# A change to a kernel

A Trainium2 kernel in raw Bass. Each change is traced through the code before it is run; then its result is given, and at the end why.

## The inputs

From the reference program:

~~~python
kernel_name = 'mk_conv_seq_d4_conv_nchw512_24daa1'
~~~

The reference program's inputs, by name, type and shape:

~~~text
x: float32 [2, 512, 32, 32]
L0_conv_bn1_g: float32 [512]
L0_conv_bn1_b: float32 [512]
L0_conv_bn2_g: float32 [512]
L0_conv_bn2_b: float32 [512]
L0_conv_qw: float32 [8, 64, 64]
L0_conv_kw: float32 [8, 64, 64]
L0_conv_vw: float32 [8, 64, 64]
L0_conv_out_w: float32 [512, 512]
L0_conv_out_b: float32 [512]
L0_conv_off_dw_w: float32 [64, 1, 6, 6]
L0_conv_off_dw_b: float32 [64]
L0_conv_off_pw_w: float32 [2, 64]
L0_conv_cpb_w1: float32 [2, 128]
L0_conv_cpb_b1: float32 [128]
L0_conv_cpb_w2: float32 [128, 128]
L0_conv_cpb_b2: float32 [128]
L0_conv_cpb_w3: float32 [128, 1]
L0_conv_cpb_b3: float32 [1]
L0_conv_mlp_w1: float32 [2048, 512]
L0_conv_mlp_b1: float32 [2048]
L0_conv_mlp_w2: float32 [512, 2048]
L0_conv_mlp_b2: float32 [512]
L1_conv_dw_w: float32 [256, 1, 3, 3]
L1_conv_dw_b: float32 [256]
L1_conv_pw_w: float32 [512, 256, 1, 1]
L1_conv_pw_b: float32 [512]
L1_conv_off_w: float32 [18, 512, 3, 3]
L1_conv_off_b: float32 [18]
L1_conv_dc_w: float32 [512, 512, 3, 3]
L1_conv_dc_b: float32 [512]
L1_conv_ln_g: float32 [512]
L1_conv_ln_b: float32 [512]
L1_conv_a_dw_w: float32 [256, 1, 3, 3]
L1_conv_a_dw_b: float32 [256]
L1_conv_a_pw_w: float32 [512, 256, 1, 1]
L1_conv_a_pw_b: float32 [512]
L2_conv_wq: float32 [64, 512]
L2_conv_bq: float32 [64]
L2_conv_wk: float32 [64, 512]
L2_conv_bk: float32 [64]
L2_conv_wv: float32 [512, 512]
L2_conv_bv: float32 [512]
L2_conv_gamma: float32 [1]
L3_conv_gn_scale: float32 [512]
L3_conv_gn_bias: float32 [512]
L3_conv_W_qkv: float32 [512, 1536]
L3_conv_b_qkv: float32 [1536]
L3_conv_W_out: float32 [512, 512]
L3_conv_b_out: float32 [512]
~~~

## The kernel

This version passes the check below. Parts that the changes do not touch are left out, as marked.

~~~python
from contextlib import ExitStack
import math
import numpy as np
import concourse.bass as bass
from concourse import mybir
F32 = mybir.dt.float32
F32R = mybir.dt.float32r
BF16 = mybir.dt.bfloat16
I32 = mybir.dt.int32
U32 = mybir.dt.uint32
ALU = mybir.AluOpType
ACT = mybir.ActivationFunctionType
AX = mybir.AxisListType
P = 128
B, C, H, W = 2, 512, 32, 32
HW = H * W
TOK = B * HW
CT = C // P
NF = 512
NT = TOK // NF
# ... lines 21 to 26 stand in the diff
    def __init__(self, nc, stack, tag):
        self.nc, self.stack, self.tag = nc, stack, tag
    def sb(self, name, shape, dt=F32, side=None):
        return self.stack.enter_context(self.nc.sbuf_tensor(f"{self.tag}_{name}", shape, dt, side=side))
    def ps(self, name, shape):
        return self.stack.enter_context(self.nc.psum_tensor(f"{self.tag}_{name}", shape, F32))
    def sem(self, name):
        sem = self.stack.enter_context(self.nc.semaphore(f"{self.tag}_{name}"))
        self.used.append(sem)
        return sem
# ... lines 37 to 45 left out
def layer0_sampling(nc, d, g):
    with ExitStack() as stack:
        s = Scope(nc, stack, "smp")
        Q, KBD, VBD, POS, PX, W1P = g["Q"], g["KBD"], g["VBD"], g["POS"], g["POSX"], g["W1P"]
        vec, ident = g["vec"], g["ident"]
        V = g["V"]
# ... lines 52 to 55 left out
        PR = H + 4
# ... lines 57 to 62 left out
        VG = s.sb("vgrid", [P, 2, PAIRS * 2 * NJ])
# ... lines 64 to 71 left out
        pk = s.ps("pk", [P, PAIRS, NJ])
# ... lines 73 to 78 left out
        grid, hx_a, hx_ready, hy_a, hy_ready, sm_ready = (s.sem("grid"), s.sem("hx_a"), s.sem("hx_ready"),
                                                          s.sem("hy_a"), s.sem("hy_ready"), s.sem("sm_ready"))
        xt_mm, xt_ready = s.sem("xt_mm"), s.sem("xt_ready")
# ... lines 82 to 94 stand in the diff
        NQ = CT * NT
        @block.sync
        def _(sp):
            sp.dma_start(vec[:], d["vec"]).then_inc(small_in, 16)
# ... lines 99 to 103 left out
            for gh in range(2):
                rows = slice(gh * DH, gh * DH + DH)
                for tile, name in ((QW, "qwT"), (KW, "kwT")):
                    sp.dma_start(tile[rows, :, gh * DH:gh * DH + DH],
                                 d[name].rearrange("(t a) c o -> a c t o", a=2)[gh]).then_inc(w_in, 16)
# ... lines 109 to 114 stand in the diff
            pool.memset(KW[:], 0.0).then_inc(zeroed, 1)
            pool.memset(QP[:], 0.0).then_inc(zeroed, 1)
            pool.memset(KBD[:], 0.0)
# ... lines 118 to 173 left out
        def _(act):
# ... lines 175 to 183 left out
            act.activation(OFG.rearrange("p (a j) -> p a j", j=NJ),
                           OFF[:].rearrange("p (a y) x -> p a (y x)", y=9)[:, :, 0:NJ], ACT.Gelu,
                           bias=V("off_dw_b")).then_inc(gelu_done, 1)
# ... lines 187 to 192 left out
            act.activation(HX[:], GP[:, 0, :], ACT.Abs, bias=V("neg_px")).then_inc(hx_a, 1)
            act.wait_ge(hx_a, 1)
            act.activation(HX[:], HX[:], ACT.Relu, bias=1.0, scale=-1.0).then_inc(hx_ready, 1)
            for c in range(HW // P):
                if c == 1:
                    act.wait_ge(pos_step, 5)
                    act.activation(U[1], U[0], ACT.Abs).then_inc(pos_abs, 1)
                    act.wait_ge(pos_abs, 1)
                    act.activation(U[1], U[1], ACT.Ln, bias=1.0).then_inc(pos_ln, 1)
                    act.activation(U[0], U[0], ACT.Sign).then_inc(pos_sgn, 1)
                if c >= 2:
                    act.wait_ge(sm_ready, c - 1)
                act.activation(HYA[:, c % 2, :], GP[:, 1, :], ACT.Abs, bias=V("neg_py", c)).then_inc(hy_a, 1)
# ... lines 206 to 209 left out
        def _(v):
# ... lines 211 to 218 left out
            for xy in range(2):
                for gh in range(2):
                    r = slice(gh * DH, gh * DH + DH)
                    v.tensor_copy(PWB[r, xy, gh, :], V("off_pw_w", xy)[r].broadcast_to([DH, P])).then_inc(pwb_ready, 1)
            for i in range(NQ):
                t, n = divmod(i, NT)
                b, half = divmod(n, 2)
                row = (t * B + b) * PR + 1 + half * (NF // W)
# ... lines 227 to 231 left out
            for dy in range(6):
                for dx in range(6):
                    src = QP[:, dy:dy + PAIRS * PR - 3:4, dx:dx + 29:4]
                    if n == 0:
                        v.tensor_scalar(OFF[:], src, V("off_dw_w", 0), None, ALU.mult).then_inc(tap, 1)
                    else:
                        v.wait_ge(tap, n)
                        v.scalar_tensor_tensor(OFF[:], src, V("off_dw_w", n), OFF[:], ALU.mult, ALU.add).then_inc(tap, 1)
# ... lines 240 to 242 left out
            for part in range(3):
                src = W1F if part == 0 else W1R[:, part - 1]
                src = src[:, :] if part == 0 else src
                v.tensor_copy(W1B[:, part, :], src).then_inc(w1_step, 1)
                n += 1
                v.wait_ge(w1_step, n)
                if part < 2:
                    v.tensor_tensor(W1R[:, part, :], src, W1B[:, part, :], ALU.subtract).then_inc(w1_step, 1)
                    n += 1
                    v.wait_ge(w1_step, n)
            v.tensor_scalar(W1S[:, 0, :], W1B[:, 0, :], V("w_part", 0), None, ALU.mult).then_inc(w1_step, 1)
# ... lines 254 to 256 left out
                v.scalar_tensor_tensor(W1S[:, part % 2, :], W1B[:, part, :], V("w_part", part), W1S[:, 1 - part % 2, :],
                                       ALU.mult, ALU.add).then_inc(w1_step, 1)
                n += 1
            v.wait_ge(w1_step, n)
            for j in range(2):
                v.tensor_scalar(W1P[:, j, :], W1S[:, 0, :], V("half_mask", j), None, ALU.mult).then_inc(w1_step, 1)
# ... lines 263 to 270 left out
            v.tensor_scalar(VG[:], VG[:], 2.0, 1.0 / 7.0, ALU.mult, ALU.mult).then_inc(grid, 1)
            v.wait_ge(grid, 3)
            v.tensor_scalar(VG[:], VG[:], -1.0, None, ALU.add).then_inc(grid, 1)
            v.wait_ge(grid, 4)
            v.tensor_scalar(GP[:], VG[:], 1.0, 16.0, ALU.add, ALU.mult).then_inc(grid, 1)
            v.wait_ge(grid, 5)
            v.tensor_scalar(GP[:, 0], GP[:, 0], -0.5, None, ALU.add).then_inc(grid, 1)
            v.tensor_scalar(GP[:, 1], GP[:, 1], -0.5, None, ALU.add).then_inc(grid, 1)
            v.tensor_scalar(VG[:, 0, :], VG[:, 0, :], V("axis_mask", 0), None, ALU.mult).then_inc(pos_step, 1)
            v.wait_ge(pos_step, 1)
# ... lines 281 to 302 stand in the diff
                    v.tensor_scalar(POS[:], UB[:], V("u_part", 0), V("u_one"), ALU.mult, ALU.add).then_inc(pos_step, 1)
                else:
# ... lines 305 to 311 stand in the diff
            v.wait_ge(pos_step, n + 1)
            v.tensor_scalar(POS[:], POS[:], V("axis_mask", 1), None, ALU.mult).then_inc(pos_step, 1)
            v.wait_ge(kv_mm, 1)
            v.tensor_copy(KV, pk[:]).then_inc(kv_ready, 1)
            v.wait_ge(k_mm, 1)
            for gh in range(2):
                r = slice(gh * DH, gh * DH + DH)
                v.tensor_scalar(KBD[r, :, gh * NJ:(gh + 1) * NJ], po[r, :].rearrange("p (a j) -> p a j", j=NJ),
                                DH ** -0.5, None, ALU.mult).then_inc(kbd_ready, 1)
            v.wait_ge(v_mm, 1)
            for gh in range(2):
                r = slice(gh * DH, gh * DH + DH)
                for par in range(2):
                    src = pt[r, par, :, 0:DH] if gh == 0 else pq[r, par, 0:4 * DH].rearrange("p (a o) -> p a o", o=DH)
                    v.tensor_copy(VBD[r, par:PAIRS:2, gh * DH:(gh + 1) * DH], src).then_inc(vbd_ready, 1)
def layer0_bias(nc, d, g):
# ... lines 328 to 342 stand in the diff
        z1 = s.ps("z1", [P, 4, NF])
        z2 = s.ps("z2", [P, 3, NF])
        zo = s.ps("zo", [P, NF])
        w_in, split, win_zero, win_ready = s.sem("w_in"), s.sem("split"), s.sem("win_zero"), s.sem("win_ready")
        exp_ready = s.sem("exp_ready")
        z1_ready, r1_ready, r2_ready, z2_ready = (s.sem("z1_ready"), s.sem("r1_ready"), s.sem("r2_ready"),
# ... lines 349 to 354 stand in the diff
        QUADS = TPI // 4
        FREE = 4
        ON_ACT = [t for t in range(TPI) if t % 4 != 2]
        def by_act(i, t):
            return i * len(ON_ACT) + FREE + sum(u <= t for u in ON_ACT) - sum(u - TPI > t for u in ON_ACT)
        def by_vector(i, t):
# ... lines 361 to 372 stand in the diff
        def _(sp):
            def store(i):
                for r in range(4):
# ... lines 376 to 411 stand in the diff
                k, bank = t % RING, t % 3
                before = t - 3 if t >= 3 else [u for u in range(TPI) if u % 3 == t][-1] - TPI
                if before % TPI in ON_ACT:
# ... lines 415 to 417 left out
                pe.wait_ge(r1_ready, i * TPI + t + 1)
                pe.matmul(z2[:, bank, :], W2A[:], R1[:, k, :], start=True, stop=False)
                pe.matmul(z2[:, bank, :], W2B[:], R1[:, k, :], start=False, stop=False)
                pe.wait_ge(r2_ready, i * TPI + t + 1)
                pe.matmul(z2[:, bank, :], W2A[:], R2[:, k, :], start=False, stop=True).then_inc(z2_ready, 1)
            def layer3(i, quad):
                if quad == 0:
# ... lines 425 to 431 stand in the diff
                mm.then_inc(h2_free, 1)
            def last_quad(i):
                pe.wait_ge(h2a, by_act(i, -1))
                pe.wait_ge(h2v, by_vector(i, -1))
# ... lines 436 to 441 stand in the diff
            pe.wait_ge(win_ready, 8)
# ... lines 443 to 450 stand in the diff
                        layer2(i, t)
                    if quad == 0:
# ... lines 453 to 473 stand in the diff
            for t in range(4):
                first_part(0, t)
            act.sem_inc(h2a, FREE)
            with act.Fori(0, ITERS) as i:
                for t in range(0, TPI, 4):
# ... lines 479 to 483 left out
                    hidden(i, t + 1)
                    hidden(i, t + 3)
        @block.vector
# ... lines 487 to 498 stand in the diff
            v.tensor_tensor(W2D, W2F[:], W2A[:].bitcast(F32), ALU.subtract).then_inc(split, 1)
            v.wait_ge(split, 2)
            v.tensor_copy(W2B[:], W2D).then_inc(split, 1)
            v.wait_ge(win_zero, 2)
            for c in range(8):
                v.tensor_copy(W3W[:, c, c:c + 1], V("cpb_w3")).then_inc(win_ready, 1)
            v.sem_inc(h2v, FREE)
            for t in range(4):
                second_part(0, t)
# ... lines 508 to 515 stand in the diff
                    if t == 0:
                        read_out(i)
            read_out(ITERS)
def layer0_attention(nc, d, g):
    with ExitStack() as stack:
        s = Scope(nc, stack, "att")
        Q, KBD, VBD, AO, ident = g["Q"], g["KBD"], g["VBD"], g["AO"], g["ident"]
        NC = HW // P
        qf, af = Q[:].rearrange("p t n -> p (t n)"), AO[:].rearrange("p t n -> p (t n)")
        BS = s.sb("bs", [P, 3, HW])
        E = s.sb("e", [P, 3, NC * 2, NJ])
        AT = s.sb("at", [P, 2, HW])
# ... lines 528 to 632 left out
def layer0_mlp(nc, d, g):
    with ExitStack() as stack:
        s = Scope(nc, stack, "mlp")
        X, AO, WO, W1, W2, V = g["X"], g["AO"], g["WO"], g["W1"], g["W2"], g["V"]
        HT = HID // P
        RING = 6
# ... lines 639 to 645 left out
        py = s.ps("py", [P, CT, NF])
# ... lines 647 to 661 left out
        def like(tile, i):
            slot = tile[:, i % RING, :]
            return slot.rearrange("p (k o) -> p k o", o=P) if i in firsts else slot
        @block.tensor
        def _(pe):
# ... lines 667 to 671 left out
            pe.sem_inc(h_free, 2)
            pe.sem_inc(hid_mm, 1)
            pe.sem_inc(proj_mm, CT)
# ... lines 675 to 716 left out
        def _(act):
            act.sem_inc(hid_ready, 4)
# ... lines 719 to 753 left out
        def _(pool):
            with pool.Fori(0, NT) as n:
                for i in range(TILES):
                    pool.wait_ge(w_a, n * TILES + i + 1)
                    pool.tensor_tensor(like(WB, i), weights(i), like(WA, i).bitcast(F32), ALU.subtract).then_inc(w_b, 1)
        @block.vector
        def _(v):
            v.tensor_scalar(s2[:], V("bn2_g", 0, CT), 1.0 / math.sqrt(1.0 + 1e-5), None, ALU.mult).then_inc(s2_ready, 1)
            v.wait_ge(s2_ready, 1)
            v.sem_inc(y_ready, CT)
            v.sem_inc(h_b, 2)
            with v.Fori(0, NT) as n:
                col = bass.ds(n * NF, NF)
                def split_norm(m):
                    v.wait_ge(xn_a, n * CT + m + 1)
                    v.tensor_tensor(XB[:, m, :], FULL[:, m % 2, :], XA[:, m, :].bitcast(F32), ALU.subtract).then_inc(xn_b, 1)
                for k in range(CT):
                    v.wait_ge(ao_a, n * CT + k + 1)
                    v.tensor_tensor(AB[:, k, :], AO[:, k, col], AA[:, k, :].bitcast(F32), ALU.subtract).then_inc(ao_b, 1)
# ... lines 773 to 796 left out
def layer1(nc, d, g):
    with ExitStack() as stack:
        s = Scope(nc, stack, "dc")
        X, GATE, V, ident, WX = g["X"], g["GATE"], g["V"], g["ident"], g["X_AS_WEIGHTS"]
        HP = H + 4
        TAPS, K2 = 9, 2
        CHUNKS = HW // P
        S = NT * TAPS * 4
        SLOTS, GR, YR = 3, 4, 4
# ... lines 806 to 810 left out
        DH = s.sb("dh", [P, CT, TOK], F32R)
# ... lines 812 to 828 left out
        A = {n: s.sb(n, [P, S]) for n in ("py", "px", "fy", "fx", "gy", "gx")}
# ... lines 830 to 836 left out
        py = s.ps("py4", [P, CT, NF])
# ... lines 838 to 840 left out
        table = [[nc.dram_tensor(f"conv_out{u}{b}", (HP * HP, C), F32).ap() for b in range(B)] for u in range(SLOTS)]
# ... lines 842 to 854 left out
        at, pooled, pool_dw, gate_mm, ga_ready, gsum, gate = (s.sem("at"), s.sem("pooled"), s.sem("pool_dw"),
# ... lines 856 to 862 left out
        part, sampled = s.sem("part"), s.sem("sampled")
# ... lines 864 to 873 left out
        def _(sp):
# ... lines 875 to 890 left out
            for u in range(SLOTS):
                for b in range(B):
                    rows = table[u][b]
                    sp.dma_start(rows[0:edge, :], ZERO[0:edge, :]).then_inc(borders, 16)
                    sp.dma_start(rows[HP * HP - edge:, :], ZERO[0:edge, :]).then_inc(borders, 16)
                    middle = rows[edge + W:edge + W + gaps * HP, :].rearrange("(y x) c -> y x c", x=HP)[:, 0:4, :]
                    sp.dma_start(middle, ZERO[0:gaps, :].unsqueeze(1).broadcast_to([gaps, 4, C])).then_inc(borders, 16)
            weights(1)
            for i, (tap, b) in enumerate(ORDER):
# ... lines 900 to 902 left out
                for c in range(CHUNKS):
                    j = i * CHUNKS + c
                    sp.wait_ge(ys_ready, j + 1)
                    for y in range(4):
                        sp.dma_start(pixels[2 + c * 4 + y, 2:2 + W, :], YS[y * W:(y + 1) * W, j % YR, :]).then_inc(stored[j % YR], 16)
# ... lines 908 to 915 left out
        def _(pool):
            pool.memset(XP[:, :, 0:H + 2:H + 1, :], 0.0).then_inc(edged, 1)
            pool.memset(XP[:, :, 1:H + 1, 0:W + 2:W + 1], 0.0).then_inc(edged, 1)
# ... lines 919 to 921 left out
            def weights_low(tap):
# ... lines 923 to 925 left out
                pool.tensor_tensor(WL[:, tap % 2], WR[:], WH[:, tap % 2].bitcast(F32), ALU.subtract).then_inc(wl_ready, 1)
# ... lines 927 to 1025 left out
        def _(act):
# ... lines 1027 to 1060 left out
            for b in range(B):
                for m in range(CT):
                    act.wait_ge(d_ready, b * CT + m + 1)
                    act.copy(DH[:, m, b * HW:(b + 1) * HW].rearrange("p (h w) -> p h w", h=H),
                             DP[:, m, b, 2:2 + H, 2:2 + W]).then_inc(dh_ready, 1)
            act.wait_ge(spilled, 16)
            act.wait_ge(at, K2 * B)
# ... lines 1068 to 1119 left out
        def _(v):
# ... lines 1121 to 1132 left out
            for b in range(B):
# ... lines 1134 to 1144 left out
                for m in range(CT):
                    o = DP[:, m, b, 2:2 + H, 2:2 + W]
                    v.tensor_scalar(o, o, MV[:, m, b, 0:1], RS[:, m, b:b + 1], ALU.subtract, ALU.mult).then_inc(d_ready, 1)
            for b in range(B):
                for m in range(CT):
                    v.wait_ge(dh_ready, b * CT + m + 1)
                    v.tensor_tensor(DL[:, m, b * HW:(b + 1) * HW].rearrange("p (h w) -> p h w", h=H),
                                    DP[:, m, b, 2:2 + H, 2:2 + W],
                                    DH[:, m, b * HW:(b + 1) * HW].rearrange("p (h w) -> p h w", h=H).bitcast(F32),
                                    ALU.subtract).then_inc(dl_ready, 1)
            for k in range(K2):
                for b in range(B):
                    v.tensor_reduce(POOLED[:, k, b, 0:1], X[:, K2 + k, b * HW:(b + 1) * HW], AX.X, ALU.max).then_inc(at, 1)
            v.wait_ge(at, K2 * B)
# ... lines 1159 to 1165 left out
            for a, name in enumerate(("y", "x")):
                pos = A["p" + name][:].rearrange("p (m q) -> p m q", q=4)
                v.tensor_tensor(pos, OT[:].rearrange("p n o q -> p (n o) q")[:, a::2, :],
                                GRID[:, a, :].rearrange("p (m q) -> p m q", q=4), ALU.add).then_inc(at, 1)
            n = K2 * B + 2
            v.wait_ge(at, n)
            for name in "yx":
                v.tensor_scalar(A["p" + name][:], A["p" + name][:], -2.0, float(H), ALU.max, ALU.min).then_inc(at, 1)
# ... lines 1174 to 1270 left out
def layer2(nc, d, g):
    with ExitStack() as stack:
        s = Scope(nc, stack, "lin")
        X, V, ident = g["X"], g["V"], g["ident"]
        D, NC = DH, HW // P
# ... lines 1276 to 1316 left out
        def _(pe):
# ... lines 1318 to 1323 left out
            def keys(b):
                if b:
                    pe.wait_ge(k_raw, b)
                for c in range(NC):
                    at = b * HW + c * P
# ... lines 1329 to 1423 left out
        def _(v):
# ... lines 1425 to 1438 left out
            for b in range(B):
                v.wait_ge(k_mm, b + 1)
                v.tensor_tensor(KT[:, b], pk[:], BK[:].unsqueeze(1).broadcast_to([P, NC, D]), ALU.add).then_inc(k_raw, 1)
# ... lines 1442 to 1462 left out
                v.tensor_scalar(KSB[:, b, :], KS[:, b:b + 1].broadcast_to([D, D]), 1e-10, None, ALU.add).then_inc(ksb_ready, 1)
# ... lines 1464 to 1470 left out
def layer3_front(nc, d, g):
    with ExitStack() as stack:
        s = Scope(nc, stack, "gn")
        X, V = g["X"], g["V"]
        qk_parts, v_heads = g["qk_parts"], g["v_heads"]
        NC, HEADS, RING = HW // P, C // DH, 4
# ... lines 1477 to 1481 left out
        R1, R2 = s.sb("r1", [P, RING, NF], F32R), s.sb("r2", [P, RING, NF], F32R)
# ... lines 1483 to 1487 left out
        std, hn_a, hn_v, qk_mm, r1_ready, r2_ready = (s.sem(n) for n in ("std", "hn_a", "hn_v", "qk_mm", "r1_ready", "r2_ready"))
        v_mm, v_ready, x_out = s.sem("v_mm"), s.sem("v_ready"), s.sem("x_out")
        part_out = [s.sem(f"part_out{r}") for r in range(RING)]
        v_out = [s.sem(f"v_out{r}") for r in range(RING)]
# ... lines 1492 to 1495 left out
        def _(sp):
            sp.dma_start(g["x_dram"], X[:].rearrange("p t n -> p (t n)")).then_inc(x_out, 16)
            for i in range(CHUNKS):
                b, c = divmod(i, NC)
                sp.wait_ge(v_ready, i + 1)
                sp.dma_start(v_heads[b, :, :, c, :].rearrange("h p e -> p h e"),
                             VE[:, i % RING, :].rearrange("p (h e) -> p h e", e=DH)).then_inc(v_out[i % RING], 16)
            for r in range(RING):
                sp.sem_inc(part_out[r], 16)
            with sp.Fori(0, B) as b, sp.Fori(0, 2) as half:
                n = b * 2 + half
                for m in range(2 * CT):
                    out = qk_parts[m, bass.ds(b, 1), :, :, bass.ds(half * NF, NF)]
                    sp.wait_ge(r1_ready, n * 2 * CT + m + 1)
                    sp.dma_start(out[0, 0], R1[:, m % RING, :].bitcast(F32)).then_inc(part_out[m % RING], 16)
                    sp.wait_ge(r2_ready, n * 2 * CT + m + 1 + RING)
                    sp.dma_start(out[0, 1], R2[:, m % RING, :].bitcast(F32)).then_inc(part_out[m % RING], 16)
            sp.wait_ge(x_out, 16)
            for r in range(RING):
                sp.wait_ge(v_out[r], 16 * CHUNKS // RING)
                sp.wait_ge(part_out[r], 32 * NT * PER + 16)
        @block.tensor
        def _(pe):
# ... lines 1519 to 1533 left out
            with pe.Fori(0, NT) as n:
                for m in range(2 * CT):
                    pe.wait_ge(r2_ready, n * 2 * CT + m + 1)
# ... lines 1537 to 1541 left out
        def _(act):
# ... lines 1543 to 1549 left out
            with act.Fori(0, NT) as n:
                for m in range(2 * CT):
                    act.wait_ge(qk_mm, n * 2 * CT + m + 1)
                    act.wait_ge(part_out[m % RING], n * 32 * PER + 32 * (m // RING) + 16)
                    act.activation(R1[:, m % RING, :], pq[:, m % RING, :], ACT.Identity, bias=V("b_qk", m)).then_inc(r1_ready, 1)
        @block.vector
        def _(v):
# ... lines 1557 to 1566 left out
            v.tensor_tensor(DV[:], MV[:, :, :, 0], GM[:, :, :, 0], ALU.subtract).then_inc(step, 1)
# ... lines 1568 to 1575 left out
            v.tensor_tensor(RS[:], RS[:], V("gn_scale", 0, CT).unsqueeze(2).broadcast_to([P, CT, B]), ALU.mult).then_inc(step, 1)
# ... lines 1577 to 1579 left out
            v.tensor_tensor(SH[:], V("gn_bias", 0, CT).unsqueeze(2).broadcast_to([P, CT, B]), SH[:], ALU.subtract).then_inc(step, 1)
# ... lines 1581 to 1585 left out
            v.sem_inc(r2_ready, RING)
            for i in range(CHUNKS):
                v.wait_ge(v_mm, i + 1)
                if i >= RING:
                    v.wait_ge(v_out[i % RING], 16 * (i // RING))
                v.tensor_tensor(VE[:, i % RING, :], pv[:, i % 2, :], BV[:], ALU.add).then_inc(v_ready, 1)
            with v.Fori(0, NT) as n:
                for m in range(2 * CT):
                    v.wait_ge(r1_ready, n * 2 * CT + m + 1)
                    v.scalar_tensor_tensor(R2[:, m % RING, :], pq[:, m % RING, :], V("b_qk", m),
                                           R1[:, m % RING, :].bitcast(F32), ALU.add, ALU.subtract).then_inc(r2_ready, 1)
def layer3_attention(nc, d, g):
    with ExitStack() as stack:
# ... lines 1599 to 1602 left out
        NC = HW // P
        STEPS = 2 * NC
        UNITS = 2 * NC
        SLOTS = 3
        GS = CT * B
# ... lines 1608 to 1616 left out
        MM = s.sb("mm", [P, 2, UNITS], F32R)
# ... lines 1618 to 1648 left out
        def _(sp):
# ... lines 1650 to 1667 left out
            def maxima(pair):
                sp.wait_ge(mt_done, pair + 1)
                for u in range(2):
                    for part in range(2):
                        row, src = DH + part, (part * 2 + u) * NC
# ... lines 1673 to 1716 left out
        def _(pe):
# ... lines 1718 to 1750 left out
            def sums(pair, half):
                h = pair * 2 + half
                pe.wait_ge(added, (h + 1) * ADDS)
                if h:
                    pe.wait_ge(rec_done, h * PIECES)
                for u in range(2):
                    pe.matmul(psm[u * DH:(u + 1) * DH, :], ONE[:], ACC[:, half, u, :], start=True, stop=True
                              ).then_inc(sum_mm, 1)
# ... lines 1759 to 1812 left out
        def _(v):
# ... lines 1814 to 1822 left out
            def maxima(pair):
# ... lines 1824 to 1832 left out
                v.tensor_tensor(MM[:, 1, :], MX[:], MM[:, 0, :].bitcast(F32), ALU.subtract).then_inc(m_step, 1)
# ... lines 1834 to 1841 left out
            def scale(pair, half):
                h = pair * 2 + half
                at = pair * HW + half * NF
                v.wait_ge(rec_done, (h + 1) * PIECES)
                v.wait_ge(pv_mm, h + 1)
                v.tensor_tensor(af[:, at:at + NF], po[:, half, :], RC[:], ALU.mult).then_inc(out_ready, 1)
# ... lines 1848 to 1870 left out
        X, AO, V = g["X"], g["AO"], g["V"]
        WO = g["W_OUT"]
        py = s.ps("py", [P, 2 * CT, NF])
# ... lines 1874 to 1907 left out
class Columns:
    def __init__(self):
        self.at, self.n, self.tile = {}, 0, None
    def add(self, name, width):
        self.at[name] = self.n
        self.n += width
# ... lines 1914 to 1924 stand in the diff
    c = Columns()
    for name, width in WEIGHT_COLUMNS + SHAPE_COLUMNS:
        c.add(name, width)
    return c
def shape_columns():
# ... lines 1930 to 1936 stand in the diff
    one = ((term >= 6) & ~((axis == 1) & (term == 7))).astype(f)
    wp = np.where((axis == 1) & (term == 6), 2, wp)
    cols = [(-(p % W)).astype(f)[:, None],
            np.stack([-(4 * c + p // W) for c in range(8)], 1).astype(f),
# ... lines 1941 to 1947 stand in the diff
            np.broadcast_to(np.concatenate([np.arange(64) % 8, np.arange(64) // 8]).astype(f), (P, 128)),
            np.full((P, 1), 1e-5, f), np.full((P, 1), 1e-6, f)]
    return np.concatenate(cols, axis=1).astype(f)
def sample_grid():
    n, tap, q = (a.reshape(1, -1) for a in np.meshgrid(np.arange(NT), np.arange(9), np.arange(4), indexing="ij"))
    p = np.arange(P)[:, None]
    return np.stack([(n % 2) * (NF // W) + q * (P // W) + p // W + tap // 3 - 1, p % W + tap % 3 - 1 + 0 * n,
                     2 * (W + 4) + 2 + 0 * n + 0 * p], axis=1).astype(np.float32)
def lay_out(inputs):
    i = {k.replace("_conv", ""): np.asarray(v) for k, v in inputs.items()}
    col = lambda a: a.reshape(-1, P).T
    both = lambda a: np.concatenate([a, a], axis=0)
    taps = lambda a: a.reshape(-1, P, 9).transpose(1, 0, 2).reshape(P, -1)
    qkv = lambda a: a.reshape(-1, C // DH, 3, DH).transpose(0, 2, 1, 3).reshape(-1, 3 * C).squeeze()
    every = lambda a: np.broadcast_to(a.reshape(1, -1), (P, a.size))
    w = {"bn1_g": col(i["L0_bn1_g"]), "bn1_b": col(i["L0_bn1_b"]), "bn2_g": col(i["L0_bn2_g"]), "bn2_b": col(i["L0_bn2_b"]),
# ... lines 1964 to 1970 stand in the diff
         "bq": both(i["L2_bq"].reshape(64, 1)), "gamma": every(i["L2_gamma"]),
         **{n: taps(i["L1_" + n]) for n in ("dw_w", "a_dw_w")},
         **{n: col(i["L1_" + n]) for n in ("pw_b", "dw_b", "a_dw_b", "a_pw_b", "dc_b", "ln_g", "ln_b")}}
    vec = np.concatenate([w[n] for n, _ in WEIGHT_COLUMNS] + [shape_columns()], axis=1)
    w1 = i["L0_cpb_w1"]
    w1rows = np.concatenate([np.concatenate([w1[a][None]] * 6 + [i["L0_cpb_b1"][None]] * 2) for _ in range(8) for a in (0, 1)])
    return {"x": i["x"], "vec": vec, "ident": np.eye(P, dtype=np.float32), "sample_grid": sample_grid(),
            "qwT": i["L0_qw"].transpose(0, 2, 1), "kwT": i["L0_kw"].transpose(0, 2, 1), "vwT": i["L0_vw"].transpose(0, 2, 1),
            "w1rows": w1rows, "cpb_w2": i["L0_cpb_w2"],
            "pw_wT": i["L1_pw_w"][:, :, 0, 0].T, "a_pw_wT": i["L1_a_pw_w"][:, :, 0, 0].T,
            "off_wT": i["L1_off_w"].transpose(2, 3, 1, 0).reshape(9, C, 18),
# ... lines 1982 to 1989 left out
def build(nc, d, out):
    Scope.used.clear()
    with ExitStack() as stack:
        s = Scope(nc, stack, "net")
        g = {"V": columns()}
        g["vec"] = g["V"].tile = s.sb("vec", [P, g["V"].n])
# ... lines 1996 to 1999 left out
        with ExitStack() as l0:
            a = Scope(nc, l0, "l0")
            SPARE = 16
            g["bias_dram"] = nc.dram_tensor("bias_dram", (SPARE + GROUPS * B * NJ, HW), F32).ap()
            g["bias"] = g["bias_dram"][SPARE:, :]
            g["Q"] = a.sb("q", [P, CT, TOK])
# ... lines 2006 to 2014 stand in the diff
            def prefetch(sp):
                for t in range(CT):
                    sp.dma_start(g["X"][:, t, :].rearrange("p (b n) -> p b n", b=B),
# ... lines 2018 to 2023 left out
            g["prefetch_w2"] = lambda eng, done: eng.dma_start(
# ... lines 2025 to 2073 left out
~~~

## The check

Each version is built for the chip and then run in the instruction-level simulator with its race detector on. The run must end, and the outputs must be finite and agree with the reference within bounds. A version can fail by a data race, a semaphore race, a deadlock, NaN or inf, wrong values, a read of memory that it has not written, or a refusal by the build. The simulator fills memory that was never written with NaN and refuses most reads of bytes that still belong to an earlier tile.

## Change 1, to the kernel above

~~~diff
--- before.py
+++ after.py
@@ -21,6 +21,7 @@
 GROUPS, DH = 8, 64
 PAIRS = CT * B
 NJ = 64
+KPI = 16
 HID = 4 * C
 class Scope:
     used = []
@@ -82,13 +83,15 @@
         kv_mm, kv_ready, k_mm, kbd_ready, v_mm, vbd_ready = (s.sem("kv_mm"), s.sem("kv_ready"), s.sem("k_mm"),
                                                              s.sem("kbd_ready"), s.sem("v_mm"), s.sem("vbd_ready"))
         qflat = QP[:].rearrange("p h w -> p (h w)")
-        U = [qflat[:, i * P * 32:(i + 1) * P * 32].rearrange("p (g q) -> p g q", q=32) for i in range(2)]
-        NTM = qflat[:, 2 * P * 32:2 * P * 32 + P * 8].rearrange("p (g e) -> p g e", e=8)
-        REST = qflat[:, 2 * P * 32 + P * 8:2 * P * 32 + P * 13].rearrange("p (k m) -> p k m", m=P)
-        NTB, W1R, W1S = REST[:, 0, :], REST[:, 1:3, :], REST[:, 3:5, :]
-        UB = s.sb("ub", [P, P, 32], BF16)
+        GS = GROUPS * B * NJ // KPI
+        U = [qflat[:, i * GS * 32:(i + 1) * GS * 32].rearrange("p (g q) -> p g q", q=32) for i in range(2)]
+        NTM = qflat[:, 2 * GS * 32:2 * GS * 32 + P * 8].rearrange("p (g e) -> p g e", e=KPI)
+        REST = qflat[:, 2 * GS * 32 + P * 8:2 * GS * 32 + P * 13].rearrange("p (k m) -> p k m", m=P)
+        NTB, W1R, W1S = REST[:, 0, 0:GS], REST[:, 1:3, :], REST[:, 3:5, :]
+        UB = s.sb("ub", [P, GS, 32], BF16)
         W1F = s.sb("w1f", [P, P])
         W1B = s.sb("w1b", [P, 3, P], BF16)
+        log_out = s.sem("log_out")
         pos_step, pos_abs, pos_ln, pos_sgn, w1_step = (s.sem("pos_step"), s.sem("pos_abs"), s.sem("pos_ln"),
                                                        s.sem("pos_sgn"), s.sem("w1_step"))
         block = s.block()
@@ -109,6 +112,14 @@
                 sp.dma_start(VW[rows, :, :],
                              d["vwT"].rearrange("(t a) c o -> a c t o", a=2)[gh]).then_inc(w_in, 16)
             sp.dma_start(W1F[:], d["w1rows"]).then_inc(w_in, 16)
+            sp.wait_ge(pos_step, 6)
+            for slot in range(2):
+                for r in range(4):
+                    for a in range(2):
+                        row = 32 * r + 16 * slot + 8 * a + 6
+                        sp.dma_start(g["log_dram"].rearrange("i s r a x -> s r a i x")[slot, r, a].unsqueeze(0),
+                                     U[0][row:row + 1]).then_inc(log_out, 16)
+            sp.wait_ge(log_out, 16 * 16)
         @block.gpsimd
         def _(pool):
             pool.memset(QW[:], 0.0)
@@ -281,22 +292,23 @@
             v.scalar_tensor_tensor(VG[:, 0, :], VG[:, 1, :], V("axis_mask", 1), VG[:, 0, :], ALU.mult, ALU.add
                                    ).then_inc(pos_step, 1)
             v.wait_ge(pos_step, 2)
-            v.tensor_tensor(NTM, VG[:, 0, :].rearrange("p (g e) -> p g e", e=8),
-                            vec[:, V.at["j_mask"]:V.at["j_mask"] + 8].unsqueeze(1).broadcast_to([P, P, 8]),
+            v.tensor_tensor(NTM, VG[:, 0, :].rearrange("p (g e) -> p g e", e=KPI),
+                            vec[:, V.at["j_mask"]:V.at["j_mask"] + KPI].unsqueeze(1).broadcast_to([P, GS, KPI]),
                             ALU.mult).then_inc(pos_step, 1)
             v.wait_ge(pos_step, 3)
             v.tensor_reduce(NTB, NTM, AX.X, ALU.add).then_inc(pos_step, 1)
             v.wait_ge(pos_step, 4)
             gq = vec[:, V.at["grid_q"]:V.at["grid_q"] + 32]
-            v.tensor_tensor(U[0], gq.unsqueeze(1).broadcast_to([P, P, 32]),
-                            NTB.unsqueeze(2).broadcast_to([P, P, 32]), ALU.subtract).then_inc(pos_step, 1)
+            v.tensor_tensor(U[0], gq.unsqueeze(1).broadcast_to([P, GS, 32]),
+                            NTB.unsqueeze(2).broadcast_to([P, GS, 32]), ALU.subtract).then_inc(pos_step, 1)
             v.wait_ge(pos_ln, 1)
             v.wait_ge(pos_sgn, 1)
             v.tensor_tensor(U[0], U[0], U[1], ALU.mult).then_inc(pos_step, 1)
             n = 6
             for part in range(3):
+                rest = U[min(part, 1)]
                 v.wait_ge(pos_step, n)
-                v.tensor_copy(UB[:], U[0]).then_inc(pos_step, 1)
+                v.tensor_copy(UB[:], rest).then_inc(pos_step, 1)
                 n += 1
                 v.wait_ge(pos_step, n)
                 if part == 0:
@@ -305,7 +317,7 @@
                     v.scalar_tensor_tensor(POS[:], UB[:], V("u_part", part), POS[:], ALU.mult, ALU.add).then_inc(pos_step, 1)
                 n += 1
                 if part < 2:
-                    v.tensor_tensor(U[0], U[0], UB[:], ALU.subtract).then_inc(pos_step, 1)
+                    v.tensor_tensor(U[1], rest, UB[:], ALU.subtract).then_inc(pos_step, 1)
                     n += 1
             v.wait_ge(pos_step, n)
             v.tensor_scalar(PX[:], POS[:], V("axis_mask", 0), None, ALU.mult).then_inc(pos_step, 1)
@@ -328,15 +340,16 @@
     with ExitStack() as stack:
         s = Scope(nc, stack, "cpb")
         POS, POSX, W1P, V = g["POS"], g["POSX"], g["W1P"], g["V"]
-        KPI = 16
         ITERS = GROUPS * B * NJ // KPI
         TPI = KPI * 2
         W2F = s.sb("w2f", [P, P])
         W2A, W2B = s.sb("w2a", [P, P], F32R), s.sb("w2b", [P, P], F32R)
         W3W = s.sb("w3w", [P, 8, 32])
-        EXP = s.sb("exp", [P, 2, HW], BF16)
+        EXP = s.sb("exp", [P, 2, NF], BF16)
         RING = 8
         R1, R2 = s.sb("r1", [P, RING, NF], F32R), s.sb("r2", [P, RING, NF], F32R)
+        SUM = s.sb("sum", [P, 4, NF])
+        LOG, TAB = s.sb("log", [P, 2, 4, 2, W]), s.sb("tab", [P, 2, 4, 2, W])
         H2 = s.sb("h2", [P, 8, NF])
         BST = s.sb("bst", [P, NF])
         W2D = BST[:, 0:P]
@@ -349,6 +362,7 @@
                                                   s.sem("z2_ready"))
         h2a, h2v = s.sem("h2_scalar"), s.sem("h2_vector")
         h2_free = s.sem("h2_free")
+        log_in, table_step, tables, sum_ready = s.sem("log_in"), s.sem("table_step"), s.sem("tables"), s.sem("sum_ready")
         staged = s.sem("bias_staged")
         stored = s.sem("bias_stored")
         block = s.block()
@@ -361,12 +375,21 @@
             return i * (TPI - len(ON_ACT)) + FREE + sum(u <= t for u in range(TPI) if u not in ON_ACT) \
                 - sum(u - TPI > t for u in range(TPI) if u not in ON_ACT)
         def quad_of(quad):
-            c, half = divmod(quad, 2)
-            return half, c // 2, c % 2, c
-        def spread(eng, group, slot):
-            eng.tensor_tensor(EXP[:, slot].rearrange("p (y x) -> p y x", x=W),
-                              POSX[:, group, :].broadcast_to([P, H, W]),
-                              POS[:, group, :].rearrange("p o y -> p y o").broadcast_to([P, H, W]),
+            k, odd = divmod(quad, 2)
+            if odd:
+                slot, half = divmod(k, 2)
+                return half, slot, slot * 2 + 1
+            half, j = divmod(k, 2)
+            return half, j, j * 2
+        def on_pe(t):
+            return t // 4 % 2 == 0
+        def first_layer(t):
+            return z1[:, t % 4, :] if on_pe(t) else SUM[:, t % 4, :]
+        def spread(eng, group, half):
+            rows = NF // W
+            eng.tensor_tensor(EXP[:, half].rearrange("p (y x) -> p y x", x=W),
+                              POSX[:, group, :].broadcast_to([P, rows, W]),
+                              POS[:, group, half * rows:half * rows + rows].rearrange("p o y -> p y o").broadcast_to([P, rows, W]),
                               ALU.add).then_inc(exp_ready, 1)
         rows_out = g["bias_dram"].rearrange("(i c r) n -> i r c n", c=4, r=4)
         @block.sync
@@ -376,36 +399,63 @@
                     for half in range(2):
                         sp.dma_start(rows_out[i, r, :, half * NF:(half + 1) * NF],
                                      BST[32 * r + 4 * half:32 * r + 4 * half + 4, :]).then_inc(stored, 16)
+            def logs(i):
+                sp.dma_start(LOG[:], g["log_dram"][i].rearrange("o s r a x -> o (s r a x)").broadcast_to([P, 2 * 4 * 2 * W])
+                             .rearrange("p (s r a x) -> p s r a x", s=2, r=4, a=2)).then_inc(log_in, 16)
+            logs(slice(0, 1))
             sp.dma_start(W2F[:], d["cpb_w2"]).then_inc(w_in, 16)
+            sp.wait_ge(tables, 2)
+            logs(slice(1, 2))
             g["prefetch"](sp)
             with sp.Fori(0, ITERS) as i:
                 sp.wait_ge(staged, i + 1)
                 store(bass.ds(i, 1))
+                sp.wait_ge(tables, i * 2 + 4)
+                logs(bass.ds((i + 2) % ITERS, 1))
             sp.wait_ge(staged, ITERS + 1)
             store(slice(ITERS, ITERS + 1))
             sp.wait_ge(stored, 16 + 128 * (ITERS + 1))
+            sp.wait_ge(log_in, 16 * (ITERS + 2))
             g["prefetch_done"](sp)
         @block.gpsimd
         def _(pool):
-            for slot in range(2):
-                spread(pool, slice(slot, slot + 1), slot)
+            def sums(quad, table_count):
+                half, slot, _ = quad_of(quad % QUADS)
+                pool.wait_ge(table_step, table_count)
+                pool.wait_ge(tables, table_count)
+                for r in range(4):
+                    pool.tensor_tensor(SUM[:, r, :].rearrange("p (y x) -> p y x", x=W),
+                                       TAB[:, slot, r, 0, :].unsqueeze(1).broadcast_to([P, NF // W, W]),
+                                       TAB[:, slot, r, 1, half * 16:half * 16 + 16].unsqueeze(2).broadcast_to([P, NF // W, W]),
+                                       ALU.add).then_inc(sum_ready, 1)
+            for half in range(2):
+                spread(pool, slice(0, 1), half)
             pool.memset(W3W[:], 0.0).then_inc(win_zero, 1)
             pool.memset(H2[:, 4:8, :], 0.0).then_inc(win_zero, 1)
+            sums(1, 1)
             pool.sem_inc(stored, 16)
             pool.sem_inc(h2_free, 1)
             with pool.Fori(0, ITERS) as i:
                 nxt = (i + 1) % ITERS
-                pool.wait_ge(z1_ready, i * QUADS + QUADS // 2)
-                spread(pool, bass.ds(nxt * 2, 1), 0)
-                pool.wait_ge(z1_ready, i * QUADS + QUADS)
-                spread(pool, bass.ds(nxt * 2 + 1, 1), 1)
+                pool.wait_ge(r2_ready, i * TPI + 8)
+                sums(3, i * 2 + 1)
+                pool.wait_ge(z1_ready, i * 4 + 2)
+                spread(pool, bass.ds(nxt, 1), 0)
+                pool.wait_ge(r2_ready, i * TPI + 16)
+                sums(5, i * 2 + 2)
+                pool.wait_ge(r2_ready, i * TPI + 24)
+                sums(7, i * 2 + 2)
+                pool.wait_ge(z1_ready, i * 4 + 4)
+                spread(pool, bass.ds(nxt, 1), 1)
+                pool.wait_ge(r2_ready, i * TPI + 32)
+                sums(9, i * 2 + 3)
         @block.tensor
         def _(pe):
             def layer1(quad):
-                half, slot, j, _ = quad_of(quad)
+                half, j, _ = quad_of(quad)
                 for r in range(4):
                     rows = slice(32 * r, 32 * r + 32)
-                    mm = pe.matmul(z1[:, r, :], W1P[rows, j, :], EXP[rows, slot, half * NF:(half + 1) * NF],
+                    mm = pe.matmul(z1[:, r, :], W1P[rows, j, :], EXP[rows, half, :],
                                    start=True, stop=True)
                 mm.then_inc(z1_ready, 1)
             def layer2(i, t):
@@ -425,7 +475,7 @@
                     pe.wait_ge(staged, i + 1)
                 pe.wait_ge(h2a, by_act(i, quad * 4 + 3))
                 pe.wait_ge(h2v, by_vector(i, quad * 4 + 3))
-                half, _, _, c = quad_of(quad)
+                half, _, c = quad_of(quad)
                 for r in range(4):
                     mm = pe.matmul(zo[32 * r:32 * r + 32, :], W3W[:, half * 4 + c, :], H2[:, (quad * 4 + r) % 8, :],
                                    start=(quad == 0), stop=False)
@@ -436,6 +486,7 @@
                 for r in range(4):
                     mm = pe.matmul(zo[32 * r:32 * r + 32, :], W3W[:, 7, :], H2[:, 4 + r, :], start=False, stop=True)
                 mm.then_inc(h2_free, 1)
+            pe.sem_inc(z2_ready, RING)
             pe.wait_ge(exp_ready, 1)
             layer1(0)
             pe.wait_ge(split, 3)
@@ -443,8 +494,6 @@
             pe.wait_ge(win_zero, 2)
             for r in range(4):
                 pe.matmul(zo[32 * r:32 * r + 32, :], W3W[:, 7, :], H2[:, 4 + r, :], start=True, stop=False)
-            pe.wait_ge(r2_ready, 4)
-            layer1(1)
             with pe.Fori(0, ITERS) as i:
                 for quad in range(QUADS):
                     for t in range(quad * 4, quad * 4 + 4):
@@ -453,21 +502,24 @@
                         last_quad(i)
                     else:
                         layer3(i, quad - 1)
-                    if quad + 2 == QUADS // 2:
-                        pe.wait_ge(exp_ready, i * 2 + 2)
-                    if quad + 2 == QUADS:
-                        pe.wait_ge(exp_ready, i * 2 + 3)
-                    pe.wait_ge(r2_ready, i * TPI + quad * 4 + 8)
-                    layer1((quad + 2) % QUADS)
+                    if quad % 2 == 0:
+                        if quad + 2 == QUADS // 2:
+                            pe.wait_ge(exp_ready, i * 2 + 2)
+                        if quad + 2 == QUADS:
+                            pe.wait_ge(exp_ready, i * 2 + 3)
+                        layer1((quad + 2) % QUADS)
             last_quad(ITERS)
         @block.scalar
         def _(act):
             def first_part(i, t):
-                if t % 4 == 0:
-                    act.wait_ge(z1_ready, i * QUADS + t // 4 + 1)
-                act.activation(R1[:, t % RING, :], z1[:, t % 4, :], ACT.Relu).then_inc(r1_ready, 1)
+                if not on_pe(t):
+                    act.wait_ge(sum_ready, i * (TPI // 2) + t // 8 * 4 + t % 4 + 1)
+                    act.wait_ge(z2_ready, i * TPI + t + 1)
+                elif t % 4 == 0:
+                    act.wait_ge(z1_ready, i * (QUADS // 2) + t // 8 + 1)
+                act.activation(R1[:, t % RING, :], first_layer(t), ACT.Relu).then_inc(r1_ready, 1)
             def hidden(i, t):
-                act.wait_ge(z2_ready, i * TPI + t + 1)
+                act.wait_ge(z2_ready, i * TPI + t + 1 + RING)
                 if t % 4 == 0:
                     act.wait_ge(h2_free, i * QUADS + t // 4 + 1)
                 act.activation(H2[:, t % 8, :], z2[:, t % 3, :], ACT.Relu, bias=V("cpb_b2")).then_inc(h2a, 1)
@@ -487,12 +539,20 @@
         def _(v):
             def second_part(i, t):
                 v.wait_ge(r1_ready, i * TPI + t + 1)
-                v.scalar_tensor_tensor(R2[:, t % RING, :], z1[:, t % 4, :], 0.0, R1[:, t % RING, :].bitcast(F32),
+                v.scalar_tensor_tensor(R2[:, t % RING, :], first_layer(t), 0.0, R1[:, t % RING, :].bitcast(F32),
                                        ALU.max, ALU.subtract).then_inc(r2_ready, 1)
+            def table(slot):
+                v.tensor_scalar(TAB[:, slot, :, 0, :], LOG[:, slot, :, 0, :], V("cpb_w1", 0), V("cpb_b1"),
+                                ALU.mult, ALU.add).then_inc(table_step, 1)
+                v.tensor_scalar(TAB[:, slot, :, 1, :], LOG[:, slot, :, 1, :], V("cpb_w1", 1), None, ALU.mult
+                                ).then_inc(tables, 1)
             def read_out(i):
                 v.wait_ge(h2_free, i * QUADS + 2)
                 v.wait_ge(stored, i * 128 + 16)
                 v.tensor_scalar(BST[:], zo[:], V("cpb_b3"), None, ALU.add).then_inc(staged, 1)
+            v.wait_ge(log_in, 16)
+            table(0)
+            table(1)
             v.wait_ge(w_in, 16)
             v.tensor_copy(W2A[:], W2F[:]).then_inc(split, 1)
             v.wait_ge(split, 1)
@@ -508,8 +568,12 @@
             with v.Fori(0, ITERS) as i:
                 for t in range(0, TPI, 4):
                     for k in range(4):
+                        if k == 3 and t in (16, 24):
+                            v.wait_ge(sum_ready, i * (TPI // 2) + (t // 8 - 1) * 8)
+                            v.wait_ge(log_in, i * 16 + 32)
+                            table(t // 8 - 2)
                         second_part(i, t + 4 + k)
-                    v.wait_ge(z2_ready, i * TPI + t + 3)
+                    v.wait_ge(z2_ready, i * TPI + t + 3 + RING)
                     v.wait_ge(h2_free, i * QUADS + t // 4 + 1)
                     v.tensor_scalar(H2[:, (t + 2) % 8, :], z2[:, (t + 2) % 3, :], V("cpb_b2"), 0.0, ALU.add, ALU.max
                                     ).then_inc(h2v, 1)
@@ -1914,11 +1978,11 @@
     def __call__(self, name, col=0, n=1):
         return self.tile[:, self.at[name] + col:self.at[name] + col + n]
 WEIGHT_COLUMNS = [("bn1_g", 4), ("bn1_b", 4), ("bn2_g", 4), ("bn2_b", 4), ("out_b", 4), ("mlp_b1", 16), ("mlp_b2", 4),
-                  ("off_dw_b", 1), ("off_dw_w", 36), ("off_pw_w", 2), ("cpb_b2", 1), ("cpb_w3", 1), ("cpb_b3", 1),
+                  ("off_dw_b", 1), ("off_dw_w", 36), ("off_pw_w", 2), ("cpb_b2", 1), ("cpb_w3", 1), ("cpb_b3", 1), ("cpb_w1", 2), ("cpb_b1", 1),
                   ("pw_b", 4), ("off_b", 1), ("dw_w", 18), ("dw_b", 2), ("a_dw_w", 18), ("a_dw_b", 2), ("a_pw_b", 4),
                   ("dc_b", 4), ("ln_g", 4), ("ln_b", 4), ("bq", 1), ("gamma", 1),
                   ("gn_scale", 4), ("gn_bias", 4), ("b_qk", 8), ("b_out", 4)]
-SHAPE_COLUMNS = [("neg_px", 1), ("neg_py", 8), ("w_part", 3), ("u_part", 3), ("u_one", 1), ("j_mask", 8), ("half_mask", 2), ("axis_mask", 2),
+SHAPE_COLUMNS = [("neg_px", 1), ("neg_py", 8), ("w_part", 3), ("u_part", 3), ("u_one", 1), ("j_mask", KPI), ("half_mask", 2), ("axis_mask", 2),
                  ("grid_q", 32), ("j_grid", 128),
                  ("eps5", 1), ("eps6", 1)]
 def columns():
@@ -1930,7 +1994,7 @@
     f = np.float32
     p = np.arange(P)
     group, half, axis, term = p // 32, (p // 16) % 2, (p // 8) % 2, p % 8
-    j8 = group + 4 * half
+    key = 8 * half + 4 * (term == 6) + group
     u_of = np.array([0, 1, 2, 0, 1, 0, 9, 9])
     w_of = np.array([0, 0, 0, 1, 1, 2, 0, 1])
     up, wp = u_of[term], w_of[term]
@@ -1941,7 +2005,7 @@
             np.stack([wp == k for k in range(3)], 1).astype(f),
             np.stack([up == k for k in range(3)], 1).astype(f),
             one[:, None],
-            np.stack([j8 == k for k in range(8)], 1).astype(f),
+            np.stack([key == k for k in range(KPI)], 1).astype(f),
             np.stack([half == k for k in range(2)], 1).astype(f),
             np.stack([axis == k for k in range(2)], 1).astype(f),
             np.broadcast_to(f(2.0) * np.arange(32, dtype=f) / f(31) - f(1.0), (P, 32)),
@@ -1964,7 +2028,7 @@
          "out_b": col(i["L0_out_b"]), "mlp_b1": col(i["L0_mlp_b1"]), "mlp_b2": col(i["L0_mlp_b2"]),
          "off_dw_b": both(i["L0_off_dw_b"].reshape(64, 1)), "off_dw_w": both(i["L0_off_dw_w"].reshape(64, 36)),
          "off_pw_w": both(i["L0_off_pw_w"].T), "cpb_b2": i["L0_cpb_b2"].reshape(P, 1), "cpb_w3": i["L0_cpb_w3"].reshape(P, 1),
-         "cpb_b3": every(i["L0_cpb_b3"]),
+         "cpb_b3": every(i["L0_cpb_b3"]), "cpb_w1": i["L0_cpb_w1"].T, "cpb_b1": i["L0_cpb_b1"].reshape(P, 1),
          "off_b": np.concatenate([np.pad(i["L1_off_b"], (0, 14)).reshape(32, 1)] * 4),
          "gn_scale": col(i["L3_gn_scale"]), "gn_bias": col(i["L3_gn_bias"]), "b_out": col(i["L3_b_out"]),
          "b_qk": col(qkv(i["L3_b_qkv"])[:2 * C]),
@@ -2006,9 +2070,10 @@
             attention = ExitStack()
             k = Scope(nc, attention, "l0k")
             g["KBD"], g["VBD"] = k.sb("kbd", [P, PAIRS, P], side="right"), k.sb("vbd", [P, PAIRS, P], side="right")
-            g["POS"] = k.sb("pos", [P, P, 32], BF16, side="right")
-            g["POSX"] = k.sb("posx", [P, P, 32], BF16, side="right")
+            g["POS"] = k.sb("pos", [P, NJ, 32], BF16, side="right")
+            g["POSX"] = k.sb("posx", [P, NJ, 32], BF16, side="right")
             g["W1P"] = k.sb("w1p", [P, 2, P], BF16, side="right")
+            g["log_dram"] = nc.dram_tensor("log_dram", (GROUPS * B * NJ // KPI, 2, 4, 2, W), F32).ap()
             layer0_sampling(nc, d, g)
             g["WO"], g["W1"] = a.sb("wo", [P, CT, C]), a.sb("w1", [P, CT, HID])
             pre = a.sem("prefetched")
~~~

### Trace

1. Hunks in order.
- `KPI = 16` becomes global; `GS = 8*2*64/16 = 64`; `U`, `NTM`, `NTB`, `UB`, `POS`, `POSX` shrink to 64 groups; new semaphore `log_out`.
- Sampling SP: after `pos_step` 6, sixteen DMAs copy rows of `U[0]` to `log_dram`.
- Vector: remainders go to `U[1]`, so `U[0]` stays intact.
- Bias layer: `EXP` is [P,2,512]; new `SUM`, `LOG`, `TAB`; semaphores `log_in`, `table_step`, `tables`, `sum_ready`.
- `quad_of` and `spread` are rewritten, `on_pe` and `first_layer` added: even quads come from PE (`z1`), odd quads from Pool (`SUM`).
- SP loads `LOG` each trip; Pool runs `sums`; PE pre-adds RING=8 to `z2_ready` and drops one `r2_ready` wait; ACT and Vector waits shift.
- Host columns `cpb_w1`, `cpb_b1`, `j_mask` (16 wide), `key`; DRAM tensor `log_dram` (64,2,4,2,32).

2. `U[0]` export. `pos_step` counts: VG multiply 1, VG combine 2, `NTM` 3, `NTB` 4, `U[0]` subtract 5, `U[0] = U[0]*U[1]` 6. SP waits for 6, and afterwards `U[0]` is only read: `rest = U[min(part, 1)]`, and the subtract writes `U[1]`. Rows are `32r+16slot+8a+6`, so term 6, `half == slot`, axis a. The DRAM side "s r a i x"[slot,r,a] unsqueezed is [1,64,32], matching `U[0][row:row+1]`. All 2·4·2 pieces are written, and `log_out` reaches 16·16 = 256 before SP ends.

3. Remainder chain. Part 0: copy (7), POS (8), subtract into `U[1]` (9), n = 9. The subtract has no wait of its own, but the wait for 7 covers `UB`, and the wait for 6 covers the last read of `U[1]`. Part 1 waits for 9 before reading `U[1]`. Shapes agree: `NTM` 1024 elements as [64,16], `NTB` [P,64].

4. `LOG` and `log_in`. Could two loads be in flight on `log_in`? `logs(0)` gives 16; Vector waits for 16, then runs `table(0)`, `table(1)`: `tables` = 2. `logs(1)` follows `sp.wait_ge(tables, 2)`. In trip i Vector waits `log_in >= 16i+32` before `table(0)` at t=16 and `table(1)` at t=24, so `tables` = 2i+4, the value SP needs for `logs(i+2)`. Trip 0: 32, 4; trip 63: 1040, 130. Loads total 66 = ITERS+2. Each load follows tables that waited on the previous one, so one is in flight. The `table_step` instruction also reads `LOG` and precedes the `tables` instruction in Vector's strict FIFO queue.

5. `TAB` against Pool. `sum_ready`: the prologue gives 4; trip i gives 16i+8 (quad 3), +12, +16 (quad 7), +20 (quad 9). Quads 1, 3 use slot 0; quads 5, 7 use slot 1. Vector at t=16 waits `sum_ready >= 16i+8` before rewriting slot 0; at t=24 it waits 16i+16 before slot 1. Both match the last reader. Pool counts: `sums(3)` needs 2i+1, `sums(5)`/`sums(7)` 2i+2, `sums(9)` 2i+3, the table written at t=16 of trip i. Consistent.

6. `SUM` reuse. `sums(3)` waits `r2_ready >= 32i+8`: `second_part` of tiles 4..7 is done, and each of those waited on `r1_ready`, so both readers are finished. 16, 24, 32 cover tiles 12..15, 20..23, 28..31. ACT reads tile t at `sum_ready >= 16i + t//8*4 + t%4 + 1`: t=4 gives 1, t=12 gives 5, t=28 gives 13. Pool touches only SBUF here, legal for GpSimd.

7. `EXP` reuse. `z1_ready`: the prologue gives 1; trip i gives quad 2 = 4i+2, quad 4 = 4i+3, quad 6 = 4i+4, next quad 0 = 4i+5. Quads 0, 2 read half 0; quads 4, 6 read half 1. Pool rewrites half 0 after 4i+2 and half 1 after 4i+4. PE waits `exp_ready` 2i+2 before quad 4 and 2i+3 before next quad 0. These agree.

8. Removed wait `pe.wait_ge(r2_ready, i*TPI + quad*4 + 8)` before `layer1`. Is `z1` overwritten under readers? `layer1(quad+2)` runs at even quad; `z1` then holds quad's tiles, and `layer2(i, quad*4+3)` has waited `r2_ready >= 32i+4·quad+4`, which covers Vector's and ACT's reads of all four banks. Closed by that line.

9. `R1`/`R2` ring. Tile t overwrites slot t%8 used by `layer2(t-8)`. Odd quads: `act.wait_ge(z2_ready, 32i+t+1)`; with the 8 preloaded this means real count t-7, tile t-8 done. Even quads wait `z1_ready`; `layer1(q)` is issued after `layer2` of quad q-2, and the Trainium skill ("TensorE: Matmul & The Clock Gate") states matmuls complete in program order. `R2` follows through `r1_ready`.

10. The preload `pe.sem_inc(z2_ready, RING)` moves the semaphore from 0 to 8 in one step. Which waits fall inside 1..7? Vector: `t+3+RING` ≥ 11. `hidden`: `t+1+RING` ≥ 9. ACT prologue: t=0..3 are `on_pe`, no such wait. The ACT loop calls at lines 479 to 483 are left out; the printed prologue stops at tile 3, and Vector's `second_part(0, 4+k)` needs `r1_ready` 5..8, which only `first_part` raises. So in trip 0 tiles 4..7 reach `act.wait_ge(z2_ready, t+1)` with values 5, 6, 7, 8. Values 5, 6, 7 are never held by the semaphore: they lie inside one bulk increment. The semaphore is 0 before it, so that increment does satisfy them and no data is unguarded, since no earlier tile exists. Other preloads printed: `pool.sem_inc(stored, 16)` is waited at exactly 16, `act.sem_inc(h2a, FREE)` has `by_act(0,-1)` = 4, and layer3's `v.sem_inc(r2_ready, RING)` is waited at m+1 = 1..4 in trip 0, the first three inside a bulk increment of 4. That last pattern stands in the version that passes; more directly, only one increment can carry the value past 5, so the wait has one source.

11. Deadlock, trip 0. Vector t=16, k=3 needs `sum_ready` 8, from `sums(3)` after `r2_ready` 8: long done. It needs `log_in` 32, issued before `prefetch`. At t=24, `sum_ready >= 16` needs `sums(7)` after `r2_ready` 24, given by tile 23 in the t=16 group, and Pool first passes `z1_ready` 2. `sums(9)` needs `r2_ready` 32 (tile 31, t=24 group); tile 36 is consumed at t=32 only, since t=28 handles tiles 32..35 from `z1`. Trip i≥1: `logs(i+1)` needs `staged >= i`, from `read_out(i-1)` at t=0 of trip i-1, and `tables` 2i+2. No cycle.

12. Correction to step 11: t runs 0..28 with tiles t+4+k, so tile 36 is tile 4 of the next trip at t=0, needing `sum_ready` 16i+17, from `sums(9)`. PE's quad 6 waits `exp_ready` 2i+3, spread early. Still no cycle.

13. Values. Key for PE rows is `8*half + group`, with j selecting half; c = 2j, so key 4c+r = 8j+r. For Pool, `8*slot+4+r`, c = 2·slot+1, key 4c+r. Both match `rows_out` "(i c r)". Quad 7 gives half 1, c 3, column 7, as `last_quad` uses. Term-6 rows have `u_part` 9, so their key does not reach POS; term 7 likewise. `cpb_w1.T` is [128,2]: axis 0 along x with bias, axis 1 along y, as `spread` lays out. `TAB` is fp32.

14. Space. Added: `SUM` 8 KiB, `LOG`+`TAB` 4 KiB. Freed: `EXP` 2 KiB, `POS`+`POSX` 8 KiB. Net 2 KiB; the total cannot be formed.

15. Weighing. Every count closes. The riskiest new accesses are `logs` rewriting `LOG` on `tables` alone, closed by `sp.wait_ge(tables, i * 2 + 4)` with Vector's queue order, and the `z1` overwrite, closed by `pe.wait_ge(r2_ready, i * TPI + t + 1)`. Residual risks are a race report on the `LOG` read signalled only by `table_step`, then the waits inside the preload. The forecast is a pass.

Verdict before the run: it passes the check (chance of passing: 62 in 100).

### Result

The version passed the check. It also gave the right result on a Trainium2 chip.

## Why change 1 passed

A near version failed with a data race:

~~~text
RaceCondition: Single-core race (core 0)
WRITE(cpb_tab) without proper synchronization with prior op READ(cpb_tab) which is Pool instruction #40, but this WRITE is only synchronized with Pool instructions through #39.
Prior Instruction I-862 :  PL TensorTensor out=[dt.float32@cpb_sum_set+1536:[[2048, 128], [1, 512]]] in=[dt.float32@cpb_tab_set+448:[[512, 128], [0, 16], [1, 32]], dt.float32@cpb_tab_set+496:[[512, 128], [1, 16], [0, 32]]] op=AluOpType.add  update:S[cpb_sum_ready]++1
[cut]
~~~

From that version to this one:

~~~diff
--- before.py
+++ after.py
@@ -570,5 +570,5 @@
                     for k in range(4):
                         if k == 3 and t in (16, 24):
-                            v.wait_ge(sum_ready, i * (TPI // 2) + t // 2)
+                            v.wait_ge(sum_ready, i * (TPI // 2) + (t // 8 - 1) * 8)
                             v.wait_ge(log_in, i * 16 + 32)
                             table(t // 8 - 2)
~~~

The tight place is Vector's rewrite of `TAB` while Pool's `sums` still reads it. `sum_ready` stands at 4 after the prologue; trip i adds quads 3, 5, 7, 9, reaching 16i+8, 16i+12, 16i+16, 16i+20. Slot 0's last reader is quad 3, slot 1's is quad 7. The line `v.wait_ge(sum_ready, i * (TPI // 2) + (t // 8 - 1) * 8)` gives 16i+8 at t=16 and 16i+16 at t=24, exactly those readers.

The near version's `t // 2` gives 16i+8, then 16i+12, which covers quad 5 only, so `table(1)` may overwrite slot 1 during `sums(7)`. The message fits: I-862 reads `cpb_tab_set+448` = 256 + 3·64 (slot 1, r=3) and `+496` = 448 + 32 + 16 (axis 1, half 1): quad 7's last add. The write is synchronized through #39, one Pool instruction short of that add and three adds further than 16i+12 gives, likely through `second_part` of tiles 28..30, which follow ACT's waits for `sum_ready` 13..15; tile 31 comes after the table.

The rule, from the message and the code's counts: a rewrite by another engine must be synchronized with the last reader, here by a wait for that reader's increment. The Trainium skill ("Trainium Architecture — The Big Picture") says engines synchronize only through semaphores, so the near version could read next-trip table values on a chip (not run).

The trace in hindsight. Step 5 decided it: 16i+8 and 16i+16 match the last readers of each slot. Step 15 ranked other accesses as riskier and omitted this one.

Step 11: "tile 36 is consumed at t=32 only" is false; t ends at 28. Step 12's repair holds: trip i+1 at t=0 handles tile 4, which is tile 36 renumbered and needs 16(i+1)+1 = 16i+17. Step 1's "drops one `r2_ready` wait" undercounts: the diff also removes `pe.wait_ge(r2_ready, 4)`, together with the `layer1(1)` it guarded.

Step 10 leaned on left-out ACT lines and the passing pattern. The pass settles, for the checker, the preload waits and the `LOG` read signalled by `table_step`.

To carry over. When one engine refills a slot of a table that another engine reads in groups, list which groups read each slot and evaluate the refill's wait expression at every value of the loop index against the count after that slot's last reader.
